# Rearranged input loading in a fused gated FP8 product and BitNet feed-forward kernel: the first batch of x arrives in two transfers, the small inputs move to the sync queue, and the gate and bias preparation runs later

A Trainium2 kernel in raw Bass, reviewed for correctness before it was run.

## The reference

~~~python
import numpy as np
import jax
import jax.numpy as jnp
def _softmax(x, axis=-1):
    return jax.nn.softmax(x, axis=axis)
def _gelu(x):
    return jax.nn.gelu(x, approximate=True)
def _silu(x):
    return jax.nn.silu(x)
def _sigmoid(x):
    return jax.nn.sigmoid(x)
def _layernorm(x, axis=-1, eps=1e-05):
    m = jnp.mean(x, axis=axis, keepdims=True)
    v = jnp.var(x, axis=axis, keepdims=True)
    return (x - m) / jnp.sqrt(v + eps)
def _scatter_add(tgt, idx, src, axis=0):
    return tgt.at[idx].add(src)
def _segment_sum(src, seg, n):
    return jax.ops.segment_sum(src, seg, n)
kernel_name = 'mk_flamingo_gated_d1_seqx_r8_c087d7'
def setup_inputs(seed: int=0):
    np.random.seed(seed)
    _w = jnp.asarray
    def _rec_inputs():
        import jax
        import jax.numpy as jnp
        _rk = jax.random.key(seed)
        x = -0.000125 + 0.9999 * jax.random.normal(jax.random.fold_in(_rk, 1), (4, 256, 256), jnp.float32)
        _lenS = 256 - jax.random.randint(jax.random.fold_in(_rk, 7), (4,), 0, max(1, 256 // 4) + 1, jnp.int32)
        _lenS2 = 256 - jax.random.randint(jax.random.fold_in(_rk, 8), (4,), 0, max(1, 256 // 4) + 1, jnp.int32)
        _ctx_2048P = jax.random.normal(jax.random.fold_in(_rk, 11), (4, 16, 256), jnp.float32)
        _ctx_2048c = jax.random.dirichlet(jax.random.fold_in(_rk, 511), 0.3 * jnp.ones((16,), jnp.float32), (4, 256))
        _ctx_2048t = jnp.einsum('bsk,bkd->bsd', _ctx_2048c, _ctx_2048P)
        _ctx_2048t = _ctx_2048t * jax.lax.rsqrt(jnp.mean(jnp.square(_ctx_2048t)) + 1e-12) * 0.953939
        ctx_2048 = -0.00010331 + 0.999899 * (_ctx_2048t + 0.3 * jax.random.normal(jax.random.fold_in(_rk, 611), (4, 256, 256), jnp.float32))
        _validS = jnp.arange(256)[None, :] < _lenS[:, None]
        _validS2 = jnp.arange(256)[None, :] < _lenS2[:, None]
        _causal = jnp.tril(jnp.ones((256, 256), dtype=bool))
        mask_Bx1xS2_ff0 = jnp.where(jnp.ones((4, 1, 256), dtype=bool), 0.0, -1000000000.0).astype(jnp.float32)
        _g = jax.random.normal(jax.random.fold_in(_rk, 9001), (2, 1), jnp.float32)
        _g = jnp.sign(_g) * jnp.maximum(jnp.abs(_g), 1.0) + (_g == 0) * 1.0
        g_xattn = _g[0]
        g_ffn = _g[1]
        return (x, ctx_2048, mask_Bx1xS2_ff0, g_xattn, g_ffn)
    x, ctx_2048, mask_Bx1xS2_ff0, g_xattn, g_ffn = _rec_inputs()
    def _L0_xattn_setup():
        import jax, jax.numpy as jnp
        import numpy as np
        FP8_E4M3_MAX = 448.0
        EPS = 1e-12
        def _fp8_quant_dequant(x):
            amax = jnp.max(jnp.abs(x))
            scale = FP8_E4M3_MAX / jnp.maximum(amax, EPS)
            q = jnp.clip(x * scale, -FP8_E4M3_MAX, FP8_E4M3_MAX).astype(jnp.float8_e4m3fn)
            return q.astype(jnp.float32) / scale
        key = jax.random.key(seed)
        k1, k2 = jax.random.split(key)
        B, M, K, N = (32, 64, 256, 256)
        inp = jax.random.normal(k1, (B, M, K), dtype=jnp.float32)
        weight = jax.random.normal(k2, (B, K, N), dtype=jnp.float32)
        bias = jnp.zeros((B, 1, N), dtype=jnp.float32)
        return {'input': inp, 'weight': weight, 'bias': bias}
    _L0_xattn_all = _L0_xattn_setup()
    _L0_xattn_in = {k: v for k, v in _L0_xattn_all.items() if k in ()}
    del _L0_xattn_all
    def _L0_ffn_setup():
        import jax, jax.numpy as jnp
        import numpy as np
        EPS_LN = 1e-05
        EPS_ACT = 1e-05
        EPS_W = 1e-08
        def _layer_norm(x):
            mu = jnp.mean(x, axis=-1, keepdims=True)
            xc = x - mu
            var = jnp.mean(xc * xc, axis=-1, keepdims=True)
            return xc * jax.lax.rsqrt(var + EPS_LN)
        def _activation_quant(x):
            scale = 127.0 / jnp.clip(jnp.max(jnp.abs(x), axis=-1, keepdims=True), EPS_ACT)
            return jnp.clip(jnp.round(x * scale), -128, 127) / scale
        def _weight_quant(w):
            scale = jnp.clip(jnp.mean(jnp.abs(w)), EPS_W)
            return jnp.clip(jnp.round(w / scale), -1, 1) * scale
        def _bitlinear(x, w, b):
            xn = _layer_norm(x)
            xq = _activation_quant(xn)
            wq = _weight_quant(w)
            return jnp.einsum('bsd,fd->bsf', xq, wq) + b
        key = jax.random.key(seed)
        k1, k2, k3, k4, k5 = jax.random.split(key, 5)
        d_model, d_ff = (256, 1024)
        B, S = (4, 256)
        x = jax.random.normal(k1, (B, S, d_model), dtype=jnp.float32)
        lim1 = 1.0 / np.sqrt(d_model)
        lim2 = 1.0 / np.sqrt(d_ff)
        w1 = jax.random.uniform(k2, (d_ff, d_model), jnp.float32, -lim1, lim1)
        b1 = jax.random.uniform(k3, (d_ff,), jnp.float32, -lim1, lim1)
        w2 = jax.random.uniform(k4, (d_model, d_ff), jnp.float32, -lim2, lim2)
        b2 = jax.random.uniform(k5, (d_model,), jnp.float32, -lim2, lim2)
        return {'x': x, 'w1': w1, 'b1': b1, 'w2': w2, 'b2': b2}
    _L0_ffn_all = _L0_ffn_setup()
    _L0_ffn_in = {k: v for k, v in _L0_ffn_all.items() if k in ('w1', 'b1', 'w2', 'b2')}
    del _L0_ffn_all
    return {'x': x, 'ctx_2048': ctx_2048, 'mask_Bx1xS2_ff0': mask_Bx1xS2_ff0, 'g_xattn': g_xattn, 'g_ffn': g_ffn, 'L0_ffn_w1': _L0_ffn_in['w1'], 'L0_ffn_b1': _L0_ffn_in['b1'], 'L0_ffn_w2': _L0_ffn_in['w2'], 'L0_ffn_b2': _L0_ffn_in['b2']}
def reference(x, ctx_2048, mask_Bx1xS2_ff0, g_xattn, g_ffn, L0_ffn_w1, L0_ffn_b1, L0_ffn_w2, L0_ffn_b2):
    import jax
    import jax.numpy as jnp
    def _L0_xattn_ref(input, weight, bias):
        import jax, jax.numpy as jnp
        import numpy as np
        FP8_E4M3_MAX = 448.0
        EPS = 1e-12
        def _fp8_quant_dequant(x):
            amax = jnp.max(jnp.abs(x))
            scale = FP8_E4M3_MAX / jnp.maximum(amax, EPS)
            q = jnp.clip(x * scale, -FP8_E4M3_MAX, FP8_E4M3_MAX).astype(jnp.float8_e4m3fn)
            return q.astype(jnp.float32) / scale
        x_dq = _fp8_quant_dequant(input)
        w_dq = _fp8_quant_dequant(weight)
        out = jnp.einsum('bmk,bkn->bmn', x_dq, w_dq)
        out = out + bias
        return out
    def _L0_ffn_ref(x, w1, b1, w2, b2):
        import jax, jax.numpy as jnp
        import numpy as np
        EPS_LN = 1e-05
        EPS_ACT = 1e-05
        EPS_W = 1e-08
        def _layer_norm(x):
            mu = jnp.mean(x, axis=-1, keepdims=True)
            xc = x - mu
            var = jnp.mean(xc * xc, axis=-1, keepdims=True)
            return xc * jax.lax.rsqrt(var + EPS_LN)
        def _activation_quant(x):
            scale = 127.0 / jnp.clip(jnp.max(jnp.abs(x), axis=-1, keepdims=True), EPS_ACT)
            return jnp.clip(jnp.round(x * scale), -128, 127) / scale
        def _weight_quant(w):
            scale = jnp.clip(jnp.mean(jnp.abs(w)), EPS_W)
            return jnp.clip(jnp.round(w / scale), -1, 1) * scale
        def _bitlinear(x, w, b):
            xn = _layer_norm(x)
            xq = _activation_quant(xn)
            wq = _weight_quant(w)
            return jnp.einsum('bsd,fd->bsf', xq, wq) + b
        h = _bitlinear(x, w1, b1)
        h = jax.nn.gelu(h, approximate=False)
        return _bitlinear(h, w2, b2)
    x = x + jnp.tanh(g_xattn[0]) * _L0_xattn_ref(_layernorm(x, axis=-1), ctx_2048, mask_Bx1xS2_ff0)
    x = x + jnp.tanh(g_ffn[0]) * _L0_ffn_ref(_layernorm(x, axis=-1), L0_ffn_w1, L0_ffn_b1, L0_ffn_w2, L0_ffn_b2)
    return x
_drawn_inputs = setup_inputs
def setup_inputs(seed=0):
    import zlib
    import numpy as np
    out = dict(_drawn_inputs(seed))
    spreads = {}
    factors = {'L0_ffn_b1': 8.0, 'L0_ffn_b2': 35.991}
    for name, (base, spread) in spreads.items():
        noise = np.random.default_rng([zlib.crc32(name.encode()), seed]).standard_normal(out[name].shape)
        drawn = base * np.exp(spread * noise) if base else spread * noise
        out[name] = jnp.asarray(drawn.astype(out[name].dtype))
    for name, factor in factors.items():
        out[name] = (out[name] * factor).astype(out[name].dtype)
    return out
~~~

## The kernel before

This version passed the check below.

Parts that the change does not touch are left out, as marked.

~~~python
from contextlib import ExitStack
import concourse.bass as bass
from concourse import mybir
ALU = mybir.AluOpType
ACT = mybir.ActivationFunctionType
AX = mybir.AxisListType
F32 = mybir.dt.float32
BF16 = mybir.dt.bfloat16
I16 = mybir.dt.int16
P = 128
FP8_MAX = 448.0
FP8_EPS = 1e-12
EPS = 1e-5
EPS_ACT = 1e-5
EPS_W = 1e-8
Q_MAX = 127.0
FLOOR = (EPS_ACT / Q_MAX) ** 2
FLOOR_ROOT = EPS_ACT / Q_MAX
EXP_BITS = 0x7F80
MANT_HALF = 0x0040
UP = float(2**20)
LEAST = 1.5 * 2.0**-6
def gated_fp8_bitnet(nc, x, ctx, mask, g_x, g_f, w1, b1, w2, b2, out):
    B, S, D = x.shape
    F = w1.shape[0]
    J = S // P
    KD = D // P
    KF = F // P
    T = B * J
    NB = 512
    NH = F // NB
    PARTS = 3
    PAIRS = PARTS * PARTS
    FP = F // P
    HB = T // 2
    LAST = T - 1
    HK = KF // 2
    HF = F // 2
    WC = KF // 2
    SQ = 3
    HT = 4
    SUM_BY_ACT = (1,)
    SUM_BY_DVE = (0, 2, 3)
    HT_BY_DVE = (0, 1, 2, 3, 4, 5, 6)
    HT_BY_ACT = (7,)
    x_rows = x.rearrange("b (p j) d -> b p j d", j=J)
    out_rows = out.rearrange("b (p j) d -> b p j d", j=J)
    ctx_rows = ctx.rearrange("b (k p) n -> b p k n", p=P)
    w1_rows = w1.rearrange("(c p) d -> p c d", p=P)
    w2_rows = w2.rearrange("(c p) f -> p c f", p=P)
    with ExitStack() as es:
        def sb(name, shape, dt=F32):
            return es.enter_context(nc.sbuf_tensor(name, shape, dt))
        def pb(name, shape, dt=F32):
            return es.enter_context(nc.psum_tensor(name, shape, dt))
        def sem(name):
            return es.enter_context(nc.semaphore(name))
        x_sb = sb("x_sb", [P, B, J, D])
        ctx_sb = sb("ctx_sb", [P, B, KD, D])
        w1_sb = sb("w1_sb", [P, KF, D])
        w2_sb = sb("w2_sb", [P, KD, F])
        mask_sb = sb("mask_sb", [B, D])
        mask_s = sb("mask_s", [B, D])
        gates = sb("gates", [P, 2])
        b1_sb = sb("b1_sb", [P, FP])
        b1_rest = sb("b1_rest", [P, PARTS - 1, FP])
        b1_parts = sb("b1_parts", [P, PARTS, FP], BF16)
        b1_rows = sb("b1_rows", [PAIRS, F], BF16)
        b2_sb = sb("b2_sb", [P, D])
        b2_gate = sb("b2_gate", [P, D])
        ident_f = sb("ident_f", [P, P])
        ident_b = sb("ident_b", [P, P], BF16)
        nident_b = sb("nident_b", [P, P], BF16)
        ones_f = sb("ones_f", [P, P])
        rows_sel = sb("rows_sel", [B, B, P])
        minus_half = sb("minus_half", [P, T])
        w_junk = sb("w_junk", [P, 2, 2, F], BF16)
        x_junk = sb("x_junk", [P, B, J, D], BF16)
        x_sum = sb("x_sum", [P, B, J])
        x_nm = sb("x_nm", [P, B, J])
        x_sqv = sb("x_sqv", [P, B, J, D])
        x_sq = sb("x_sq", [P, B, J])
        x_mx = sb("x_mx", [P, B, J])
        x_ve = sb("x_ve", [P, B, J])
        x_iv = sb("x_iv", [P, B, J])
        x_ratio = sb("x_ratio", [P, B, J])
        x_rstd = sb("x_rstd", [P, B, J])
        x_rs = sb("x_rs", [P, B, J])
        ctx_max = sb("ctx_max", [P, B])
        part_max = sb("part_max", [P, 2])
        amax2 = sb("amax2", [2, 1])
        amax_diag = sb("amax_diag", [2, 2])
        amax_x = sb("amax_x", [P, 1])
        amax_c = sb("amax_c", [P, 1])
        scale_x = sb("scale_x", [P, 1])
        scale_c = sb("scale_c", [P, 1])
        unscale = sb("unscale", [P, 1])
        tanh_g = sb("tanh_g", [P, 2])
        coef = sb("coef", [P, 1])
        w_abs = sb("w_abs", [P, 2, 2])
        w_scale = sb("w_scale", [P, 2])
        w_inv = sb("w_inv", [P, 2])
        w_fac = sb("w_fac", [P, 2])
        wq = sb("wq", [P, 2, KF * D], I16)
        w1T = sb("w1T", [P, KD, F], BF16)
        w2T = sb("w2T", [P, KF, D], BF16)
        v = sb("v", [P, B, 2, J * D])
        magnet = sb("magnet", [P, 2, 2, J * D], BF16)
        cq = sb("cq", [P, B, KD, D], BF16)
        xT = sb("xT", [P, B, J, KD, P], BF16)
        x1 = sb("x1", [P, B, J, D])
        y = sb("y", [P, B, J, D])
        s_sum = sb("s_sum", [P, B, J])
        s_nm = sb("s_nm", [P, B, J])
        s_sqv = sb("s_sqv", [P, 2, J, D])
        s_sq = sb("s_sq", [P, B, J])
        s_mx = sb("s_mx", [P, B, J])
        s_ge = sb("s_ge", [P, B, 2, J])
        s_ar = sb("s_ar", [P, B, 2, J])
        s_t = sb("s_t", [P, B, J])
        s_f = sb("s_f", [P, B, J])
# ... lines 122 to 149 left out
        p_u = p_N[0:PAIRS, NB // 2:NB // 2 + J * P // 2].bitcast(BF16)
        x_in = [sem(f"x_in{b}") for b in range(B)]
        ctx_in = [sem(f"ctx_in{b}") for b in range(B)]
        w_in = [[sem(f"w{m + 1}_in{n}") for n in range(2)] for m in range(2)]
        gates_in = sem("gates_in")
        mask_in = sem("mask_in")
        b1_in = sem("b1_in")
        b1_split = sem("b1_split")
        b1_ready = sem("b1_ready")
# ... lines 159 to 170 left out
        x_sq_done = sem("x_sq_done")
        x_mx_done = sem("x_mx_done")
        x_ve_done = sem("x_ve_done")
        x_iv_done = sem("x_iv_done")
        x_rstd_done = sem("x_rstd_done")
        x_ratio_done = sem("x_ratio_done")
        x_rs_done = sem("x_rs_done")
        ctx_max_done = sem("ctx_max_done")
        part_x_done = sem("part_x_done")
        part_c_done = sem("part_c_done")
        amaxT_done = sem("amaxT_done")
        amax2_done = sem("amax2_done")
        diag_done = sem("diag_done")
        amaxB_done = sem("amaxB_done")
        amax_x_done = sem("amax_x_done")
        amax_c_done = sem("amax_c_done")
        scale_x_done = sem("scale_x_done")
        scale_c_done = sem("scale_c_done")
        unscale_done = sem("unscale_done")
        coef_done = sem("coef_done")
        mask_s_done = sem("mask_s_done")
        w_abs_done = [sem(f"w{m + 1}_abs_done") for m in range(2)]
        w_sum_psum = sem("w_sum_psum")
        w_scale_done = sem("w_scale_done")
        w_inv_done = sem("w_inv_done")
        w_fac_done = sem("w_fac_done")
        wq_done = sem("wq_done")
        wT_psum = sem("wT_psum")
        wT_done = sem("wT_done")
        b2_gated = sem("b2_gated")
        vx_done = sem("vx_done")
        vc_done = sem("vc_done")
        exp_x_done = sem("exp_x_done")
        exp_c_done = sem("exp_c_done")
        magnet_x_done = sem("magnet_x_done")
        magnet_c_done = sem("magnet_c_done")
        c_big_done = sem("c_big_done")
        cq_done = sem("cq_done")
        xT_psum = sem("xT_psum")
        xT_done = sem("xT_done")
        a_psum = sem("a_psum")
        x1_done = sem("x1_done")
        x1b_done = sem("x1b_done")
        s_nm_done = sem("s_nm_done")
        s_sq_done = sem("s_sq_done")
        s_mx_done = sem("s_mx_done")
        s_e_done = sem("s_e_done")
        s_g_done = sem("s_g_done")
        s_ar_done = sem("s_ar_done")
        s_t_done = sem("s_t_done")
        s_f_done = sem("s_f_done")
        s_u_done = sem("s_u_done")
        u_rest = sem("u_rest")
        u_ready = sem("u_ready")
        x1q_done = sem("x1q_done")
        x1qT_psum = sem("x1qT_psum")
        x1qT_done = sem("x1qT_done")
        uT_psum = sem("uT_psum")
        uT_done = sem("uT_done")
        h_psum = sem("h_psum")
        h_done = sem("h_done")
        h_nm_done = sem("h_nm_done")
        h_sq_done = sem("h_sq_done")
        h_mx_done = sem("h_mx_done")
        h_e_done = sem("h_e_done")
        h_g_done = sem("h_g_done")
        h_ar_done = sem("h_ar_done")
        h_rw_done = sem("h_rw_done")
        h_f_done = sem("h_f_done")
        hq_done = sem("hq_done")
        hq_dve_done = sem("hq_dve_done")
        hT_psum = sem("hT_psum")
        hT_act_done = sem("hT_act_done")
        hT_dve_done = sem("hT_dve_done")
        y_psum = sem("y_psum")
        y_done = sem("y_done")
        block = es.enter_context(nc.Block())
        @block.sync
        def _(sp):
            for b in range(B):
                sp.dma_start(x_sb[:, b], x_rows[b]).then_inc(x_in[b], 16)
            for b in range(B):
                sp.dma_start(ctx_sb[:, b], ctx_rows[b]).then_inc(ctx_in[b], 16)
            for n in range(2):
                sp.dma_start(w1_sb[:, n * WC:(n + 1) * WC], w1_rows[:, n * WC:(n + 1) * WC]).then_inc(w_in[0][n], 16)
            for n in range(2):
                sp.dma_start(w2_sb[:, n:n + 1], w2_rows[:, n:n + 1]).then_inc(w_in[1][n], 16)
            sp.dma_start(b2_sb[:, :], b2.partition_broadcast(P)).then_inc(b2_in, 16)
            sp.wait_ge(b1_ready, PARTS)
            for m in range(PARTS):
                for r in range(PARTS):
                    sp.dma_start(b1_rows[PARTS * r + m:PARTS * r + m + 1, :].rearrange("o (p c) -> o p c", c=FP),
                                 b1_parts[:, m, :]).then_inc(b1_rows_in, 16)
            for t in range(T):
                sp.wait_ge(y_done, t + 1)
                sp.dma_start(out_rows[t // J, :, t % J], y[:, t // J, t % J]).then_inc(out_done, 16)
            sp.wait_ge(out_done, 16 * T)
        @block.gpsimd
        def _(pool):
            pool.memset(ident_f[:, :], 0.0).then_inc(c_pool, 1)
            pool.memset(minus_half[:, :], -0.5).then_inc(half_done, 1)
            pool.memset(ones_f[:, :], 1.0).then_inc(ones_done, 1)
            pool.wait_ge(c_pool, 1)
            pool.affine_select(out=ident_f[:, :], in_=ident_f[:, :], compare_op=ALU.not_equal, fill=1.0,
                               base=0, pattern=[[-1, P]], channel_multiplier=1).then_inc(ident_done, 1)
            pool.wait_ge(half_done, 1)
            def x_mean(b):
                if b in SUM_BY_ACT:
                    pool.wait_ge(x_sum_act, J * (SUM_BY_ACT.index(b) + 1))
                else:
                    pool.wait_ge(x_sum_dve, SUM_BY_DVE.index(b) + 1)
                pool.tensor_scalar(x_nm[:, b], x_sum[:, b], -1.0 / D, 1.0, ALU.mult, ALU.mult).then_inc(x_nm_done, 1)
            def bias_parts():
                pool.wait_ge(b1_in, 16)
                pool.tensor_copy(b1_parts[:, 0], b1_sb[:, :]).then_inc(b1_ready, 1)
                pool.wait_ge(b1_ready, 1)
                pool.tensor_tensor(b1_rest[:, 0], b1_sb[:, :], b1_parts[:, 0], ALU.subtract).then_inc(b1_split, 1)
                pool.wait_ge(b1_split, 1)
                pool.tensor_copy(b1_parts[:, 1], b1_rest[:, 0]).then_inc(b1_ready, 1)
                pool.wait_ge(b1_ready, 2)
                pool.tensor_tensor(b1_rest[:, 1], b1_rest[:, 0], b1_parts[:, 1], ALU.subtract).then_inc(b1_split, 1)
                pool.wait_ge(b1_split, 2)
                pool.tensor_copy(b1_parts[:, 2], b1_rest[:, 1]).then_inc(b1_ready, 1)
            def x_rows_std():
                pool.wait_ge(x_ve_done, 1)
                pool.tensor_tensor(x_rstd[:, :, :].rearrange("p b j -> p (b j)"),
                                   x_ve[:, :, :].rearrange("p b j -> p (b j)"), minus_half[:, :], ALU.pow)\
                    .then_inc(x_rstd_done, 1)
            def x_rows_scale():
                pool.wait_ge(amax_x_done, 1)
                pool.tensor_tensor(scale_x[:, :], amax_x[:, :], minus_half[:, 0:1], ALU.pow).then_inc(scale_x_done, 1)
                pool.wait_ge(scale_x_done, 1)
                pool.wait_ge(x_rstd_done, 1)
                pool.tensor_scalar(x_rs[:, :, :].rearrange("p b j -> p (b j)"),
                                   x_rstd[:, :, :].rearrange("p b j -> p (b j)"), scale_x[:, 0:1], 1.0,
                                   ALU.mult, ALU.mult).then_inc(x_rs_done, 1)
            def x_scaled(b):
                pool.wait_ge(x_rs_done, 1)
                pool.wait_ge(x_nm_done, b + 1)
                pool.wait_ge(x_in[b], 16)
                for j in range(J):
                    pool.tensor_scalar(v[:, b, 0, j * D:(j + 1) * D], x_sb[:, b, j], x_nm[:, b, j:j + 1],
                                       x_rs[:, b, j:j + 1], ALU.add, ALU.mult).then_inc(vx_done, 1)
            def mask_scaled():
                pool.wait_ge(mask_in, 16)
                pool.wait_ge(scale_x_done, 1)
                pool.wait_ge(scale_c_done, 1)
                pool.tensor_scalar(mask_s[:, :], mask_sb[:, :], scale_x[0:B, 0:1], scale_c[0:B, 0:1],
                                   ALU.mult, ALU.mult).then_inc(mask_s_done, 1)
            def gated_bias():
                pool.wait_ge(tanh_done, 1)
                pool.wait_ge(b2_in, 16)
                pool.tensor_scalar(b2_gate[:, :], b2_sb[:, :], tanh_g[:, 1:2], 1.0, ALU.mult, ALU.mult).then_inc(b2_gated, 1)
            def norm_mean(b):
                pool.wait_ge(x1_done, J * (b + 1))
                pool.tensor_scalar(s_nm[:, b], s_sum[:, b], -1.0 / D, 1.0, ALU.mult, ALU.mult).then_inc(s_nm_done, 1)
            def norm_floor(b):
                pool.wait_ge(s_sq_done, J * (b + 1))
                pool.tensor_scalar(s_ge[:, b, 1], s_sq[:, b], FLOOR * (1.0 + EPS) / float(D) ** 3, FLOOR * EPS * EPS,
                                   ALU.mult, ALU.add).then_inc(s_e_done, 1)
            def norm_rows(b):
                pool.wait_ge(s_g_done, b + 1)
                pool.wait_ge(s_e_done, b + 1)
                pool.tensor_tensor(s_ar[:, b].rearrange("p e j -> p (e j)"), s_ge[:, b].rearrange("p e j -> p (e j)"),
                                   minus_half[:, 0:2 * J], ALU.pow).then_inc(s_ar_done, 1)
            def norm_round(b):
                pool.wait_ge(s_ar_done, b + 1)
                pool.wait_ge(s_nm_done, b + 1)
                for j in range(J):
                    pool.tensor_scalar(x1q[:, b, j], x1[:, b, j], s_nm[:, b, j:j + 1], s_ar[:, b, 0, j:j + 1],
                                       ALU.add, ALU.mult).then_inc(x1q_done, 1)
            def scale_part(b, r):
                rest = s_rest[:, r - 1, b] if r else s_u[:, b]
                if r == 0:
                    pool.wait_ge(s_u_done, b + 1)
                else:
                    pool.wait_ge(u_rest, (PARTS - 1) * b + r)
                pool.tensor_copy(u_parts[:, b, :, r], rest.rearrange("p (j o) -> p j o", o=1)
                                 .broadcast_to([P, J, PARTS])).then_inc(u_ready, 1)
            def scale_rest(b, r):
                last = s_rest[:, r - 1, b] if r else s_u[:, b]
                pool.wait_ge(u_ready, PARTS * b + r + 1)
                pool.tensor_tensor(s_rest[:, r, b], last, u_parts[:, b, :, r, 0], ALU.subtract).then_inc(u_rest, 1)
            def scale_parts(b):
                scale_part(b, 0)
                scale_rest(b, 0)
                scale_part(b, 1)
                scale_rest(b, 1)
                scale_part(b, 2)
            def residual_out(t):
                b, j = t // J, t % J
                pool.wait_ge(x1_done, t + 1)
                pool.wait_ge(b2_gated, 1)
                pool.tensor_tensor(y[:, b, j], x1[:, b, j], b2_gate[:, :], ALU.add).then_inc(x1b_done, 1)
            def hidden_mean(t):
                pool.wait_ge(h_done, t + 1)
                pool.tensor_scalar(h_nm[:, t:t + 1], h_sum[:, t:t + 1], -1.0 / F, 1.0, ALU.mult, ALU.mult)\
                    .then_inc(h_nm_done, 1)
            def hidden_floor(t):
                pool.wait_ge(h_sq_done, t + 1)
                pool.tensor_scalar(h_ge[:, t, 1:2], h_sq[:, t:t + 1], FLOOR / float(F) ** 3, FLOOR * EPS,
                                   ALU.mult, ALU.add).then_inc(h_e_done, 1)
            def hidden_rows(t):
                pool.wait_ge(h_g_done, t + 1)
                pool.wait_ge(h_e_done, t + 1)
                pool.tensor_tensor(h_ar[:, t], h_ge[:, t], minus_half[:, 0:2], ALU.pow).then_inc(h_ar_done, 1)
            def hidden_round(t):
                pool.wait_ge(h_ar_done, t + 1)
                pool.wait_ge(h_nm_done, t + 1)
                if t >= HB:
                    pool.wait_ge(hT_psum, t - HB + 1)
                cols = F if t < LAST else HF
                pool.tensor_scalar(hq[:, t % HB, 0:cols], h[:, t, 0:cols], h_nm[:, t:t + 1], h_ar[:, t, 0:1],
                                   ALU.add, ALU.mult).then_inc(hq_done, 1)
            def hidden_gate(t):
                pool.wait_ge(h_ar_done, t + 1)
                pool.wait_ge(w_fac_done, 2)
                pool.tensor_scalar(h_rw[:, t:t + 1], h_ar[:, t, 1:2], w_fac[:, 1:2], 1.0, ALU.mult, ALU.mult)\
                    .then_inc(h_rw_done, 1)
            x_mean(0)
            bias_parts()
            x_mean(1)
            x_mean(2)
            x_mean(3)
            x_rows_std()
            x_rows_scale()
            x_scaled(0)
            mask_scaled()
            x_scaled(1)
            x_scaled(2)
            x_scaled(3)
            gated_bias()
            norm_mean(0)
            residual_out(0)
            residual_out(1)
            norm_floor(0)
            norm_rows(0)
            residual_out(2)
            residual_out(3)
            norm_round(0)
            scale_parts(0)
            norm_mean(1)
            residual_out(4)
            norm_floor(1)
            residual_out(5)
            norm_mean(2)
            norm_floor(2)
            norm_rows(1)
            norm_round(1)
            hidden_mean(0)
            scale_parts(1)
            norm_rows(2)
            hidden_floor(0)
            norm_round(2)
            scale_parts(2)
            hidden_mean(1)
            norm_mean(3)
            hidden_rows(0)
            hidden_floor(1)
            hidden_gate(0)
            hidden_round(0)
            norm_floor(3)
            hidden_rows(1)
            norm_rows(3)
            hidden_mean(2)
            hidden_mean(3)
            norm_round(3)
            hidden_floor(2)
            scale_parts(3)
            hidden_floor(3)
            hidden_gate(1)
            hidden_round(1)
            hidden_rows(2)
            hidden_rows(3)
            hidden_gate(2)
            hidden_gate(3)
            hidden_floor(4)
            hidden_round(2)
            hidden_round(3)
            hidden_floor(5)
            hidden_rows(4)
            hidden_gate(4)
            hidden_mean(4)
            hidden_mean(5)
            hidden_mean(6)
            hidden_round(4)
            hidden_rows(5)
            hidden_mean(7)
            hidden_floor(6)
            hidden_round(5)
            hidden_rows(6)
            hidden_floor(7)
            hidden_round(6)
            hidden_rows(7)
            hidden_round(7)
            hidden_gate(5)
            hidden_gate(6)
            hidden_gate(7)
            residual_out(6)
            residual_out(7)
        @block.scalar
        def _(act):
            act.dma_start(gates[:, 0:1], g_x.partition_broadcast(P)).then_inc(gates_in, 16)
            act.dma_start(gates[:, 1:2], g_f.partition_broadcast(P)).then_inc(gates_in, 16)
            act.dma_start(b1_sb[:, :], b1.rearrange("(p c) -> p c", c=FP)).then_inc(b1_in, 16)
            act.dma_start(mask_sb[:, :], mask.rearrange("b o n -> (o b) n")).then_inc(mask_in, 16)
            nc.scalar.preload_act_table(ACT.Gelu)
            def x_sum_a(b):
                act.wait_ge(x_in[b], 16)
                for j in range(J):
                    nc.scalar.activation(x_junk[:, b, j], x_sb[:, b, j], ACT.Copy,
                                         accum_out=x_sum[:, b, j:j + 1]).then_inc(x_sum_act, 1)
            def x_squares(b):
                act.wait_ge(x_in[b], 16)
                if b in SUM_BY_ACT:
                    act.wait_ge(x_sum_act, J * (SUM_BY_ACT.index(b) + 1))
                else:
                    act.wait_ge(x_sum_dve, SUM_BY_DVE.index(b) + 1)
                for j in range(J):
                    nc.scalar.activation(x_sqv[:, b, j], x_sb[:, b, j], ACT.Square, bias=x_sum[:, b, j:j + 1],
                                         scale=-float(D), accum_out=x_sq[:, b, j:j + 1]).then_inc(x_sq_done, 1)
            def weight_abs(m, n):
                act.wait_ge(w_in[m][n], 16)
                flat = (w1_sb, w2_sb)[m][:, :, :].rearrange("p c n -> p (c n)")[:, n * F:(n + 1) * F]
                nc.scalar.activation(w_junk[:, m, n], flat, ACT.Abs, accum_out=w_abs[:, m, n:n + 1]).then_inc(w_abs_done[m], 1)
            def gates_tanh():
                act.wait_ge(gates_in, 32)
                nc.scalar.activation(tanh_g[:, :], gates[:, :], ACT.Tanh).then_inc(tanh_done, 1)
            def ctx_scaled(b):
                act.wait_ge(scale_c_done, 1)
                act.wait_ge(ctx_in[b], 16)
                nc.scalar.activation(v[:, b, 1], ctx_sb[:, b].rearrange("p k d -> p (k d)"), ACT.Copy,
                                     scale=scale_c[:, 0:1]).then_inc(vc_done, 1)
            def xT_out(b):
                act.wait_ge(xT_psum, b + 1)
                nc.scalar.activation(xT[:, b].rearrange("p j k s -> p (j k s)"), p_X[:, :], ACT.Copy).then_inc(xT_done, 1)
            def norm_squares(b):
                act.wait_ge(x1_done, J * (b + 1))
                if b >= 2:
                    act.wait_ge(s_mx_done, b - 1)
                for j in range(J):
                    nc.scalar.activation(s_sqv[:, b % 2, j], x1[:, b, j], ACT.Square, bias=s_sum[:, b, j:j + 1],
                                         scale=-float(D), accum_out=s_sq[:, b, j:j + 1]).then_inc(s_sq_done, 1)
            def norm_T_out(b):
                act.wait_ge(x1qT_psum, b + 1)
                nc.scalar.activation(x1qT[:, b].rearrange("p j k s -> p (j k s)"), p_x1q.bitcast(I16), ACT.Copy)\
                    .then_inc(x1qT_done, 1)
            def scale_T_out(b):
                act.wait_ge(uT_psum, b + 1)
                nc.scalar.activation(uT[:, b].rearrange("p j s -> p (j s)"), p_u, ACT.Copy).then_inc(uT_done, 1)
            def gelu(t):
                act.wait_ge(h_psum, t + 1)
                act.wait_ge(s_f_done, t // J + 1)
                nc.scalar.activation(h[:, t], p_h[t % 2][:, :, :].rearrange("p a n -> p (a n)"), ACT.Gelu,
                                     scale=s_f[:, t // J, t % J:t % J + 1],
                                     accum_out=h_sum[:, t:t + 1]).then_inc(h_done, 1)
            def squares(t):
                act.wait_ge(h_done, t + 1)
                if t >= SQ:
                    act.wait_ge(h_mx_done, t - SQ + 1)
                nc.scalar.activation(h_sqv[:, t % SQ], h[:, t], ACT.Square, bias=h_sum[:, t:t + 1], scale=-float(F),
                                     accum_out=h_sq[:, t:t + 1]).then_inc(h_sq_done, 1)
            def hT_out(t):
                act.wait_ge(hT_psum, t + 1)
                if t >= HT:
                    act.wait_ge(y_psum, t - HT + 1)
                chunks = KF if t < LAST else HK
                nc.scalar.activation(hqT[:, t % HT, 0:chunks].rearrange("p c s -> p (c s)"),
                                     p_hTs[t % 2][:, 0:chunks].rearrange("p c s -> p (c s)").bitcast(I16), ACT.Copy)\
                    .then_inc(hT_act_done, 1)
            x_squares(0)
            gates_tanh()
            x_sum_a(1)
            x_squares(1)
            x_squares(2)
            x_squares(3)
            weight_abs(0, 0)
            weight_abs(0, 1)
            weight_abs(1, 0)
            ctx_scaled(0)
            ctx_scaled(1)
            ctx_scaled(2)
            ctx_scaled(3)
            weight_abs(1, 1)
            xT_out(0)
            xT_out(1)
            norm_squares(0)
            xT_out(2)
            xT_out(3)
            norm_squares(1)
            norm_T_out(0)
            scale_T_out(0)
            norm_squares(2)
            gelu(0)
            squares(0)
            norm_T_out(1)
            scale_T_out(1)
            gelu(1)
            norm_T_out(2)
            squares(1)
            norm_squares(3)
            scale_T_out(2)
            gelu(2)
            gelu(3)
            squares(2)
            squares(3)
            norm_T_out(3)
            gelu(4)
            scale_T_out(3)
            squares(4)
            gelu(5)
            squares(5)
            gelu(6)
            squares(6)
            gelu(7)
            squares(7)
            hT_out(7)
        @block.vector
        def _(dve):
            V = nc.vector
            dve.wait_ge(ident_done, 1)
            V.tensor_copy(ident_b[:, :], ident_f[:, :]).then_inc(ident_copies, 1)
            V.tensor_scalar(nident_b[:, :], ident_f[:, :], -1.0, None, ALU.mult).then_inc(ident_copies, 1)
            V.tensor_copy(rows_sel[:, :, :], ident_f[0:B, 0:B].rearrange("p (b o) -> p b o", o=1).broadcast_to([B, B, P]))\
                .then_inc(ident_copies, 1)
            def x_sum_d(b):
                dve.wait_ge(x_in[b], 16)
                V.tensor_reduce(x_sum[:, b], x_sb[:, b], AX.X, ALU.add).then_inc(x_sum_dve, 1)
            def x_largest(b):
                dve.wait_ge(x_sq_done, J * (b + 1))
                V.tensor_reduce(x_mx[:, b], x_sqv[:, b], AX.X, ALU.max).then_inc(x_mx_done, 1)
            def ctx_largest(b):
                dve.wait_ge(ctx_in[b], 16)
                V.tensor_reduce(ctx_max[:, b:b + 1], ctx_sb[:, b], AX.XY, ALU.max,
                                apply_absolute_value=True).then_inc(ctx_max_done, 1)
            def x_variances():
                dve.wait_ge(x_sq_done, J * B)
                V.tensor_scalar(x_ve[:, :, :], x_sq[:, :, :], 1.0 / float(D) ** 3, EPS, ALU.mult, ALU.add)\
                    .then_inc(x_ve_done, 1)
                dve.wait_ge(x_ve_done, 1)
                V.reciprocal(x_iv[:, :, :], x_ve[:, :, :]).then_inc(x_iv_done, 1)
            def x_part():
                dve.wait_ge(x_iv_done, 1)
                dve.wait_ge(x_mx_done, B)
                V.scalar_tensor_tensor(out=x_ratio[:, :, :], in0=x_mx[:, :, :], scalar=1.0 / float(D) ** 2,
                                       in1=x_iv[:, :, :], op0=ALU.mult, op1=ALU.mult).then_inc(x_ratio_done, 1)
                dve.wait_ge(x_ratio_done, 1)
                V.tensor_reduce(part_max[:, 0:1], x_ratio[:, :, :], AX.XY, ALU.max).then_inc(part_x_done, 1)
            def ctx_part():
                dve.wait_ge(ctx_max_done, B)
                V.tensor_reduce(part_max[:, 1:2], ctx_max[:, :], AX.X, ALU.max).then_inc(part_c_done, 1)
            def largest():
                dve.wait_ge(amaxT_done, 1)
                V.tensor_reduce(amax2[:, :], p_A[0:2, 0, 0:P], AX.X, ALU.max).then_inc(amax2_done, 1)
                dve.wait_ge(amax2_done, 1)
                V.tensor_scalar(amax_diag[:, :], ident_f[0:2, 0:2], amax2[:, 0:1], None, ALU.mult).then_inc(diag_done, 1)
            def largest_guards():
                dve.wait_ge(amaxB_done, 1)
                V.tensor_scalar(amax_x[:, :], p_A[:, 0, 0:1], FP8_EPS ** 2, 1.0 / FP8_MAX ** 2, ALU.max, ALU.mult)\
                    .then_inc(amax_x_done, 1)
                V.tensor_scalar(amax_c[:, :], p_A[:, 0, 1:2], FP8_EPS, 1.0 / FP8_MAX, ALU.max, ALU.mult)\
                    .then_inc(amax_c_done, 1)
                dve.wait_ge(amax_c_done, 1)
                V.reciprocal(scale_c[:, :], amax_c[:, :]).then_inc(scale_c_done, 1)
            def unscaling():
                dve.wait_ge(scale_x_done, 1)
                V.tensor_scalar(unscale[:, :], amax_x[:, :], scale_x[:, 0:1], amax_c[:, 0:1], ALU.mult, ALU.mult)\
                    .then_inc(unscale_done, 1)
                dve.wait_ge(unscale_done, 1)
                dve.wait_ge(tanh_done, 1)
                V.tensor_scalar(coef[:, :], unscale[:, :], tanh_g[:, 0:1], None, ALU.mult).then_inc(coef_done, 1)
            def weight_scale(m):
                dve.wait_ge(w_sum_psum, m + 1)
                V.tensor_scalar(w_scale[:, m:m + 1], p_sum[:, m:m + 1], 1.0 / (F * D), EPS_W, ALU.mult, ALU.max)\
                    .then_inc(w_scale_done, 1)
                dve.wait_ge(w_scale_done, m + 1)
                V.reciprocal(w_inv[:, m:m + 1], w_scale[:, m:m + 1]).then_inc(w_inv_done, 1)
                if m == 0:
                    V.tensor_scalar(w_fac[:, 0:1], w_scale[:, 0:1], FLOOR_ROOT, None, ALU.mult).then_inc(w_fac_done, 1)
                else:
                    dve.wait_ge(tanh_done, 1)
                    V.tensor_scalar(w_fac[:, 1:2], w_scale[:, 1:2], tanh_g[:, 1:2], FLOOR_ROOT, ALU.mult, ALU.mult)\
                        .then_inc(w_fac_done, 1)
            def weight_round(m, n):
                dve.wait_ge(w_inv_done, m + 1)
                dve.wait_ge(w_in[m][n], 16)
                flat = (w1_sb, w2_sb)[m][:, :, :].rearrange("p c n -> p (c n)")[:, n * F:(n + 1) * F]
                V.tensor_scalar(wq[:, m, n * F:(n + 1) * F], flat, w_inv[:, m:m + 1], -1.0, ALU.mult, ALU.max)\
                    .then_inc(wq_done, 1)
            def weight_out(m, n):
                dve.wait_ge(wT_psum, 2 * m + n + 1)
                if m == 0:
                    dst = w1T[:, :, n * HF:(n + 1) * HF]
                    src = p_w[0][n].rearrange("p (k c) -> p k c", k=KD)
                else:
                    dst = w2T[:, :, n * P:(n + 1) * P]
                    src = p_w[1][n].rearrange("p (c d) -> p c d", c=KF)
                V.tensor_scalar(dst, src.bitcast(I16), 1.0, None, ALU.min).then_inc(wT_done, 1)
            def exponent(b, m):
                dve.wait_ge(*((vx_done, J * (b + 1)), (vc_done, b + 1))[m])
                if b >= 2 and m == 0:
                    dve.wait_ge(xT_psum, b - 1)
                if b >= 2 and m == 1:
                    dve.wait_ge(cq_done, b - 1)
                high = v[:, b, m].bitcast(I16).rearrange("p (n e) -> p n e", e=2)[:, :, 1]
                V.tensor_scalar(magnet[:, b % 2, m].bitcast(I16), high, EXP_BITS, MANT_HALF,
# ... lines 677 to 687 left out
            def first_residual(b):
                dve.wait_ge(a_psum, b + 1)
                dve.wait_ge(coef_done, 1)
                for j in range(J):
                    V.scalar_tensor_tensor(out=x1[:, b, j], in0=p_A[:, j], scalar=coef[:, 0:1], in1=x_sb[:, b, j],
                                           op0=ALU.mult, op1=ALU.add, accum_out=s_sum[:, b, j:j + 1]).then_inc(x1_done, 1)
            def norm_largest(b):
# ... lines 695 to 844 left out
        def _(pe):
            M = nc.tensor
# ... lines 847 to 1041 left out
_INS = ['x', 'ctx_2048', 'mask_Bx1xS2_ff0', 'g_xattn', 'g_ffn', 'L0_ffn_w1', 'L0_ffn_b1', 'L0_ffn_w2', 'L0_ffn_b2']
_OUTS = [((4, 256, 256), 'float32')]
def kernel(**inputs):
# ... lines 1045 to 1050 left out
    for name in _INS:
        a = _np.ascontiguousarray(inputs[name])
        arrays[f"in_{name}_dram"] = a
        args.append(nc.dram_tensor(f"in_{name}_dram", a.shape, _mybir.dt.from_np(a.dtype), kind="ExternalInput").ap())
    for i, (shape, dtype) in enumerate(_OUTS):
        dt = _mybir.dt.from_np(_np.dtype(dtype))
        args.append(nc.dram_tensor(f"out_{i}_dram", shape, dt, kind="ExternalOutput").ap())
# ... lines 1058 to 1062 left out
~~~

## The change

The change brings the first rows of x on chip sooner, so that the statistics that lead to the FP8 scale can start earlier. Batch 0 of x is loaded as two transfers, one per row group, and `X_LOADS` gives each reader the count that means its whole batch has landed. The gates, `b1` and the mask are now loaded from the sync queue after x and ctx, which frees the scalar engine's start. The gate tanh and the three-way split of `b1` move behind the x statistics, because nothing needs them until later.

~~~diff
--- before.py
+++ after.py
@@ -38,8 +38,9 @@
     HF = F // 2
     WC = KF // 2
     SQ = 3
     HT = 4
+    X_LOADS = (32, 16, 16, 16)
     SUM_BY_ACT = (1,)
     SUM_BY_DVE = (0, 2, 3)
     HT_BY_DVE = (0, 1, 2, 3, 4, 5, 6)
     HT_BY_ACT = (7,)
@@ -246,12 +247,18 @@
         y_done = sem("y_done")
         block = es.enter_context(nc.Block())
         @block.sync
         def _(sp):
-            for b in range(B):
+            for j in range(J):
+                sp.dma_start(x_sb[:, 0, j], x_rows[0, :, j]).then_inc(x_in[0], 16)
+            for b in range(1, B):
                 sp.dma_start(x_sb[:, b], x_rows[b]).then_inc(x_in[b], 16)
             for b in range(B):
                 sp.dma_start(ctx_sb[:, b], ctx_rows[b]).then_inc(ctx_in[b], 16)
+            sp.dma_start(gates[:, 0:1], g_x.partition_broadcast(P)).then_inc(gates_in, 16)
+            sp.dma_start(gates[:, 1:2], g_f.partition_broadcast(P)).then_inc(gates_in, 16)
+            sp.dma_start(b1_sb[:, :], b1.rearrange("(p c) -> p c", c=FP)).then_inc(b1_in, 16)
+            sp.dma_start(mask_sb[:, :], mask.rearrange("b o n -> (o b) n")).then_inc(mask_in, 16)
             for n in range(2):
                 sp.dma_start(w1_sb[:, n * WC:(n + 1) * WC], w1_rows[:, n * WC:(n + 1) * WC]).then_inc(w_in[0][n], 16)
             for n in range(2):
                 sp.dma_start(w2_sb[:, n:n + 1], w2_rows[:, n:n + 1]).then_inc(w_in[1][n], 16)
@@ -306,9 +313,9 @@
                                    ALU.mult, ALU.mult).then_inc(x_rs_done, 1)
             def x_scaled(b):
                 pool.wait_ge(x_rs_done, 1)
                 pool.wait_ge(x_nm_done, b + 1)
-                pool.wait_ge(x_in[b], 16)
+                pool.wait_ge(x_in[b], X_LOADS[b])
                 for j in range(J):
                     pool.tensor_scalar(v[:, b, 0, j * D:(j + 1) * D], x_sb[:, b, j], x_nm[:, b, j:j + 1],
                                        x_rs[:, b, j:j + 1], ALU.add, ALU.mult).then_inc(vx_done, 1)
             def mask_scaled():
@@ -387,13 +394,13 @@
                 pool.wait_ge(w_fac_done, 2)
                 pool.tensor_scalar(h_rw[:, t:t + 1], h_ar[:, t, 1:2], w_fac[:, 1:2], 1.0, ALU.mult, ALU.mult)\
                     .then_inc(h_rw_done, 1)
             x_mean(0)
-            bias_parts()
             x_mean(1)
             x_mean(2)
             x_mean(3)
             x_rows_std()
+            bias_parts()
             x_rows_scale()
             x_scaled(0)
             mask_scaled()
             x_scaled(1)
@@ -469,20 +476,16 @@
             residual_out(6)
             residual_out(7)
         @block.scalar
         def _(act):
-            act.dma_start(gates[:, 0:1], g_x.partition_broadcast(P)).then_inc(gates_in, 16)
-            act.dma_start(gates[:, 1:2], g_f.partition_broadcast(P)).then_inc(gates_in, 16)
-            act.dma_start(b1_sb[:, :], b1.rearrange("(p c) -> p c", c=FP)).then_inc(b1_in, 16)
-            act.dma_start(mask_sb[:, :], mask.rearrange("b o n -> (o b) n")).then_inc(mask_in, 16)
             nc.scalar.preload_act_table(ACT.Gelu)
             def x_sum_a(b):
-                act.wait_ge(x_in[b], 16)
+                act.wait_ge(x_in[b], X_LOADS[b])
                 for j in range(J):
                     nc.scalar.activation(x_junk[:, b, j], x_sb[:, b, j], ACT.Copy,
                                          accum_out=x_sum[:, b, j:j + 1]).then_inc(x_sum_act, 1)
             def x_squares(b):
-                act.wait_ge(x_in[b], 16)
+                act.wait_ge(x_in[b], X_LOADS[b])
                 if b in SUM_BY_ACT:
                     act.wait_ge(x_sum_act, J * (SUM_BY_ACT.index(b) + 1))
                 else:
                     act.wait_ge(x_sum_dve, SUM_BY_DVE.index(b) + 1)
@@ -538,13 +541,13 @@
                 nc.scalar.activation(hqT[:, t % HT, 0:chunks].rearrange("p c s -> p (c s)"),
                                      p_hTs[t % 2][:, 0:chunks].rearrange("p c s -> p (c s)").bitcast(I16), ACT.Copy)\
                     .then_inc(hT_act_done, 1)
             x_squares(0)
-            gates_tanh()
             x_sum_a(1)
             x_squares(1)
             x_squares(2)
             x_squares(3)
+            gates_tanh()
             weight_abs(0, 0)
             weight_abs(0, 1)
             weight_abs(1, 0)
             ctx_scaled(0)
@@ -593,9 +596,9 @@
             V.tensor_scalar(nident_b[:, :], ident_f[:, :], -1.0, None, ALU.mult).then_inc(ident_copies, 1)
             V.tensor_copy(rows_sel[:, :, :], ident_f[0:B, 0:B].rearrange("p (b o) -> p b o", o=1).broadcast_to([B, B, P]))\
                 .then_inc(ident_copies, 1)
             def x_sum_d(b):
-                dve.wait_ge(x_in[b], 16)
+                dve.wait_ge(x_in[b], X_LOADS[b])
                 V.tensor_reduce(x_sum[:, b], x_sb[:, b], AX.X, ALU.add).then_inc(x_sum_dve, 1)
             def x_largest(b):
                 dve.wait_ge(x_sq_done, J * (b + 1))
                 V.tensor_reduce(x_mx[:, b], x_sqv[:, b], AX.X, ALU.max).then_inc(x_mx_done, 1)
~~~

## The check

The check is the build for the chip, then a run in the instruction-level simulator with its race detector on. The run must end, and the outputs must be finite and agree with the reference within bounds. The ways it can end:

A. it passes
B. a data race: two accesses to the same memory (SBUF, PSUM or DRAM) that nothing orders, a PSUM bank conflict among them
C. a semaphore race: a wait that different increments can meet, or an increment or clear that is not ordered with a wait and can change what the wait sees
D. deadlock or hang: instructions wait on each other for ever, whether the build finds the cycle, the simulator stops, or the run times out
E. NaN or inf turns up in an output or on the way
F. wrong values: finite, but they differ from the reference by more than the check allows
G. a read of memory that was never written or still holds another tile's data, or an access out of bounds
H. the build refuses the kernel: no space, an operand or instruction that the hardware rules do not allow, or a check of the builder such as low-precision accumulation
I. the chip stops the program with an error

## The review, before the run

**Split load of x, batch 0 (the riskiest edit).** `S = 256` and `P = 128` give `J = 2`. The loop `for j in range(J)` therefore issues two DMAs, each with `.then_inc(x_in[0], 16)`, for a final value of 32.
- `X_LOADS = (32, 16, 16, 16)` matches: 32 for batch 0, and 16 for batches 1 to 3, which keep one DMA each.
- The Trainium skill's "DMA: Bandwidth & Descriptors" page warns that transfers sharing a semaphore can meet an intermediate wait with mixed partial completions. Here the wait is for the total, so only both transfers in full can meet it. `gates_in` with its wait of 32 already has this shape.
- A leftover `wait_ge(x_in[0], 16)` would be the fault to fear. All four visible waits were converted: `x_scaled`, `x_sum_a`, `x_squares` and `x_sum_d`.
- `first_residual` also reads `x_sb`, but waits on `a_psum` and `coef_done`. DVE has already passed `x_sum_d(0)` at 32, and `coef` follows the statistics of every batch.

**Shapes.** `x_rows[0, :, j]` is [128, 256] with a row step of `J * D`, and `x_sb[:, 0, j]` is [128, 256]. The output DMA already indexes `out_rows[t // J, :, t % J]` in the same way. The two halves are disjoint and together cover the batch.

**Small loads moved to SP.** The four DMAs keep their access patterns, semaphores and increments.
- SP issues them before its first wait, `sp.wait_ge(b1_ready, PARTS)`, so no load sits behind a wait that needs it.
- Readers still wait: `gates_in` 32 in `gates_tanh`, `b1_in` 16 in `bias_parts`, `mask_in` 16 in `mask_scaled`.
- SP is a hardware-descriptor queue like ACT, and nothing here casts or accumulates. `b2` already uses `partition_broadcast` there.

**`gates_tanh` after `x_squares(3)`.** The visible readers of `tanh_g` are `gated_bias`, `unscaling` and `weight_scale(1)`, and each has its own `tanh_done` wait.
- - ACT needs only x loads, `x_sum_dve` and its own `x_sum_act` before it reaches the tanh.
- `unscaling` waits first on `scale_x_done`, which already follows all x squares, so no cycle forms.
- `weight_scale(1)` needs `weight_abs(1, 1)`, which is later than the tanh on ACT in both versions.

**`bias_parts` after `x_rows_std`.** Pool now reaches it after `x_ve_done`.
- - The visible chain behind that is x loads, DVE and ACT sums, ACT squares (`x_sq_done` at 8) and `x_variances`. No visible step of it needs `b1_rows`.
- Pool then waits for `b1_in`, an unconditional load. SP's bias DMAs and the PE bias product run later, but are not cut off.
- A cycle would need DVE to wait on PE ahead of `x_variances` while PE already waits on `b1_rows_in`. Those sequences are not shown. The bias rows feed the hidden product, far downstream, so this is unlikely.
- Inside `bias_parts` every dependent Pool pair keeps its wait (`b1_ready` 1, `b1_split` 1, `b1_ready` 2, `b1_split` 2). Its buffers are disjoint from the x statistics.

**Lost orderings.** Later Pool signals such as `x_rstd_done` no longer imply `b1_parts`, but its reader waits on `b1_ready` at 3. Signals such as `x_sum_act` no longer imply `tanh_g`, and its visible readers wait on `tanh_done`. `x_mean` still runs 0 to 3, so `x_nm_done >= b + 1` keeps its meaning. `minus_half` is still covered by the `half_done` wait.

**Memory and numerics.** No tensor, PSUM bank, semaphore or arithmetic changes. The ACT functions are the same in another order, so values should be identical.

The place that deserves least trust is `x_in[0]`: an unseen reader still at 16 would break it. Next is the unseen PE position of the bias wait.

Chances: A 93%, B 2%, C 2%, D 1.5%, E 0.2%, F 0.5%, G 0.3%, H 0.4%, I 0.1%.

Forecast: A

## The result

The version passed the check. It also gave the right result on a Trainium2 chip.

## Which parts matter

Each of these was run through the same check:

- the change without its part at lines 250 to 254 (from `for b in range(B):`) of the kernel before: deadlocked ("DeadlockException: Deadlock detected! / simulate(): machine quiescent with 28 timeline(s) still parked — deadlock: /   core 0 I-103: parked on SemWait { wait: SyncWait { sync_type: semaphore, id: 126, ant_name: Some("x_sum_dve"), wait_mode: sem_ge_imm, wait_value: Some(1), wait_reg: None }, receive_overhead_ns: 35 }")
- the change without its part at lines 310 to 391 (from `pool.wait_ge(x_in[b], 16)`) of the kernel before: failed with a data race ("RaceCondition: Single-core race (core 0) / WRITE(b1_parts) without proper synchronization with prior op READ(b1_parts) that updates b1_rows_in to 32, but this WRITE only waited on b1_rows_in >= 0. The prior op is SDMA packets on HWDGE queue of SP (qSPDynamicHW) engines 0,1,2,3,4,5,6,7,8,9,10,11,12,13,14,15 (#19 on engine 0). / Prior Instruction I-72 :  SP DMACopy out=[dt.bfloat16@b1_rows_set+3072:[[1024, 1], [8, 128], [1, 8]]] in=[dt.bfloat16@b1_parts_set:[[24, 128], [1, 1], [1, 8]]] queue=qSPDynamicHW mode=Copy oob_is_err=True cce_op=AluOpType.bypass si")
- the change without its part at lines 396 to 479 (from `x_rows_scale()`) of the kernel before: failed with a data race ("RaceCondition: Single-core race (core 0) / WRITE(gates) without proper synchronization with prior op WRITE(gates) that updates gates_in to 16, but this WRITE only waited on gates_in >= 0. Both are SDMA packets (numbered per (queue, engine) ring, over the whole run, in the order their producers registered them): prior is packets on HWDGE queue of Activation (qActDynamicHW) engines 0,1,2,3,4,5,6,7,8,9,10,11,12,13,14,15 (#0 on engine 0); current is packets on HWDGE queue of SP (qSPDynamicHW) engines 0,1,2,3,4,5,6,7,8,9,10,11,12,13,14,15 (#9 on engine 0): di")

## Why

The change holds because each thing it moved exists exactly once in its new place, and because the changed count is matched by its readers.

**Batch 0 of x.** `for j in range(J)` issues two loads, each `.then_inc(x_in[0], 16)`, so the semaphore ends at 32. `X_LOADS = (32, 16, 16, 16)` asks for 32 there. Only the two full transfers can meet that wait, so both row groups have landed when a reader passes.

The run without lines 250 to 254 shows the opposite mismatch.
- In code order, SP issues a single load of batch 0, which adds 16. DVE's `x_sum_d(0)` waits for `X_LOADS[0]`, which is 32, before its reduction increments `x_sum_dve`. Pool's `x_mean(0)` waits for `x_sum_dve` at 1.
- Pool waits for DVE, and DVE waits for 16 more from a load that nobody issues.
- The printed line shows only the wait on `x_sum_dve` at 1. That value belongs to batch 0 (`SUM_BY_DVE.index(0) + 1`). ACT's `x_squares(0)` would stop at its own `x_in` wait first, so among the printed lines the parked waiter is Pool's.
- That variant also lacks the four small loads, so even with the count mended ACT would have hung later at `gates_in` and Pool at `b1_in`.

The opposite slip, a first reader such as `x_sum_d` left at 16 while two loads run, was not run. One load, or a mix of partial completions of both, could then meet the wait before both row groups had landed.

**`bias_parts`, one call.** The old call after `x_mean(0)` is gone and the new one stands before `x_rows_scale()`. The run without lines 310 to 391 keeps the old call, so the function runs twice.
- SP passes `sp.wait_ge(b1_ready, PARTS)` after the first call and starts copying `b1_parts` into `b1_rows`. The second call writes `b1_parts` again, and nothing orders that write after the copies.
- The named copy writes at offset 3072 with a row step of 1024. That is row 3, so `m = 0`, `r = 1`, the second copy, which takes `b1_rows_in` to 32.
- The variant also puts `x_scaled` back to 16. The reported race is about `b1_parts`, so the run says nothing of that wait. `x_scaled(0)` already follows `x_mean(0)` on Pool, and `x_mean(0)` follows DVE's wait at 32, so it may be harmless. That edit alone was not run.

**The small loads, one issuer.** The run without lines 396 to 479 leaves the four loads on ACT as well as on SP.
- Both queues then write `gates` with nothing between them, and the detector stops there.
- The SP packet is #9 on engine 0. Two plus three x loads and four ctx loads come before it, so #9 fits the first gates load.
- That variant has no `bias_parts()` call at all, so SP would have stood for ever at `b1_ready`. The race was reported first.

**Later tanh.** The visible readers of `tanh_g` (`gated_bias`, `unscaling`, `weight_scale(1)`) each wait for `tanh_done`, so the move takes no ordering from them. The move was not left out on its own.

**Not settled.** The whole change passed, so the hidden PE order forms no cycle with the later bias. Which single converted wait is needed, and whether the change is faster, no run shows.

## On a chip

On a chip the 16 DMA engines finish independently, and the Trainium skill's "DMA: Bandwidth & Descriptors" page says two transfers on one semaphore can fill an intermediate count between them. The code waits for the full 32 on `x_in[0]`, so it does not depend on which load lands first. The version also gave the right result on a Trainium2 chip, though nothing shown says how many runs that was.

## The review in hindsight

The forecast was right. The deciding step was the count: two loads of 16 make 32, `X_LOADS[0]` is 32, and "All four visible waits were converted". The left-out run at lines 250 to 254 confirms one direction of it: a wait for 32 over a single load of 16 hangs.

There is one real gap. The review wrote of the moved loads that they "keep their access patterns, semaphores and increments", and it checked `bias_parts` for its new position. It never stated that the old copies were gone. Two of the three left-out runs failed on exactly that: a second `bias_parts()` raced on `b1_parts`, and a second set of loads raced on `gates`. The diff's minus lines close both points, and each deserved a line.

It also said that an unseen reader of `x_in[0]` still at 16 "would break it". That is stronger than the code supports: a reader already ordered behind DVE's wait at 32, as `x_scaled(0)` is, need not break. No run isolates this.

## What to carry to other kernels

When one load is split into several on one semaphore, change the final count and every wait together, and wait for the total. A wait above the sum of the increments hangs, as the run with one load against 32 shows. When an instruction or a helper call is moved, count it in both places: with a leftover call `b1_parts` was written again with nothing ordering that write after a transfer that reads it, and leftover loads wrote `gates` from two queues.
